# A change to a kernel

A Trainium2 kernel in raw Bass. Each change is traced through the code before it is run; then its result is given, and at the end why.

## The inputs

From the reference program:

~~~python
kernel_name = 'mk_vit_tower_d1_tok_img768_r4_faa3a1'
~~~

The reference program's inputs, by name, type and shape:

~~~text
x: float32 [64, 3, 96, 96]
L0_tok_W: float32 [192, 768]
L0_tok_b: float32 [192]
L0_tok_class_token: float32 [1, 192]
L0_tok_pos_embedding: float32 [37, 192]
L0_attn_Wq: float32 [192, 192]
L0_attn_bq: float32 [192]
L0_attn_Wk: float32 [192, 192]
L0_attn_bk: float32 [192]
L0_attn_Wv: float32 [192, 192]
L0_attn_bv: float32 [192]
L0_ffn_ln1_g: float32 [192]
L0_ffn_ln1_b: float32 [192]
L0_ffn_qkv_w: float32 [192, 576]
L0_ffn_qkv_b: float32 [576]
L0_ffn_proj_w: float32 [192, 192]
L0_ffn_proj_b: float32 [192]
L0_ffn_ln2_g: float32 [192]
L0_ffn_ln2_b: float32 [192]
L0_ffn_gate_w: float32 [192, 8]
L0_ffn_w1: float32 [8, 192, 768]
L0_ffn_b1: float32 [8, 768]
L0_ffn_w2: float32 [8, 768, 192]
L0_ffn_b2: float32 [8, 192]
~~~

## The kernel

This version passes the check below. Parts that the changes do not touch are left out, as marked.

~~~python
import numpy as np
import concourse.bass as bass
from concourse import mybir
from contextlib import ExitStack
IMAGES, CHANNELS, SIDE, PATCH = 64, 3, 96, 16
PER_SIDE = SIDE // PATCH
PATCHES = PER_SIDE * PER_SIDE
TOK = PATCHES + 1
DIM, HEADS = 192, 12
HD = DIM // HEADS
EXPERTS, HID = 8, 768
PIX = CHANNELS * PATCH * PATCH
P = 128
TI = 3
TT = TI * TOK
NT = -(-IMAGES // TI)
TAIL = (IMAGES - (NT - 1) * TI) * TOK
# ... lines 18 to 20 left out
D1 = DIM - P
AUG = D1 + 4
SLOT = 32
SH = P // SLOT
MT = HEADS // SH
VW = HD + 1
# ... lines 27 to 36 left out
XS, W1S, W2S = 16.0, 256.0, 256.0
# ... lines 38 to 41 left out
def inside(t, off):
    return not isinstance(t, int) or 0 <= t + off < NT
def build(nc, x, pos, tok_b, cls, w_emb, wqk_a, wqk_b, wv_a, wv_b, ln1, ln2_g, ln2_b, proj, gate, w1, b1, w2, b2,
          ident_in, aug_in, route_in, tri_in, keep_in, slots, ymoe, out):
    f32 = mybir.dt.float32
    i32, f16 = mybir.dt.int32, mybir.dt.float16
    ALU, ACT, AX = mybir.AluOpType, mybir.ActivationFunctionType, mybir.AxisListType.X
    ctx = ExitStack()
    with ctx:
        def sb(name, shape, dt=f32):
            return ctx.enter_context(nc.sbuf_tensor(name, shape, dt))
        def sem(name):
            return ctx.enter_context(nc.semaphore(name))
        ident = sb("ident", [P, P])
        posbuf = sb("posbuf", [TT, 2 * DIM])
        posb, bias_cls = posbuf[:, 0:DIM], posbuf[:, DIM:2 * DIM]
        wqka = sb("wqka", [P, 2, 2 * MT * P])
        wqkb = sb("wqkb", [P, 2, 2 * MT * P])
# ... lines 60 to 67 stand in the diff
        patches = embbuf[:, 0:2 * GT * KC * TT].rearrange("p (b g c t) -> p b g c t", b=2, g=GT, c=KC)
        wemb = embbuf[:, 2 * GT * KC * TT:].rearrange("p (c d) -> p c d", d=DIM)
        st_a, st_b, st_l = (embbuf[:, i * HID:(i + 1) * HID] for i in range(3))
        st_w2 = embbuf[:, 3 * HID:3 * HID + HC * DIM]
        st_b2 = embbuf[0:2, 3 * HID + HC * DIM:3 * HID + HC * DIM + DIM]
        tmp_l = sb("tmp_l", [D1 + 2, HID], f16)
        tmp_b2 = sb("tmp_b2", [2, DIM], f16)
        w1ah = sb("w1ah", [P, EXPERTS * HID], f16)
        w1al = sb("w1al", [P, EXPERTS * HID], f16)
        w1bh = sb("w1bh", [P, EXPERTS * HID], f16)
        w1bl = sb("w1bl", [D1 + 2, EXPERTS * HID], f16)
        w2h = sb("w2h", [P, EXPERTS * HC * DIM], f16)
        w2l = sb("w2l", [P, EXPERTS * HC * DIM], f16)
        b2hl = sb("b2hl", [2, EXPERTS * DIM], f16)
# ... lines 82 to 85 left out
        rows16 = rows0[:, :, 0:DIM].bitcast(f16)
# ... lines 87 to 92 left out
        xn = sb("xn", [TT, 2, DIM])
        xt_a = sb("xt_a", [P, 2, TT])
        xt_b = sb("xt_b", [AUG, 2, TT])
        qxbuf = sb("qxbuf", [P, 2 * MT * SH * TT])
# ... lines 97 to 106 stand in the diff
        NE = NT * EXPERTS
        first, second, oh, cnt, place, logits = (
            spare[0:TT, i * NE:(i + 1) * NE].rearrange("p (t e) -> p t e", e=EXPERTS) for i in range(6))
        etf = wva[0:1, :, :].rearrange("p l n -> p (l n)")[:, 0:NS * EXPERTS].rearrange(
# ... lines 111 to 116 left out
        RC = {}
        at = 0
        for name, shape in (("iota", (NT, EXPERTS)), ("thr", (EXPERTS, MAXT)), ("tri8", (EXPERTS, EXPERTS)),
                            ("tile", (NS, EXPERTS)), ("dest", (2, NT)), ("outside", (1, NT)), ("valid", (1, NT)),
# ... lines 121 to 127 stand in the diff
        tri = posbuf[:, 0:2 * TT].rearrange("p (a t) -> p a t", a=2)
        h32 = qxbuf[:, 0:HC * ST]
        hh = [qxbuf[:, HC * ST:HC * ST * 3 // 2].bitcast(f16), ptbuf[:, 0:HC * ST // 2].bitcast(f16)]
        hl = [wqkb[:, :, :].rearrange("p l n -> p (l n)")[:, i * HC * ST // 2:(i + 1) * HC * ST // 2].bitcast(f16)
              for i in range(2)]
        xs = [v.rearrange("p (j n) -> p j n", j=SUB)
              for v in (ptbuf[:, HC * ST // 2:HC * ST // 2 + SUB * XW], ktbuf[:, 0:SUB * XW])]
        yg = spare[:, 0:2 * SUB * DIM].rearrange("p (b j d) -> p b j d", b=2, j=SUB)
        xt16 = spare[:, 2 * SUB * DIM:4 * SUB * DIM].bitcast(f16).rearrange("p (b i n) -> p b i n", b=2, i=3)
        xl16 = sb("xl16", [D1 + 2, 2, ST], f16)
        ones16 = sb("ones16", [2, P], f16)
        identh = sb("identh", [P, P], f16)
        dest = sb("dest", [P, 2, SUB], i32)
        fields = sb("fields", [P, NS, SUB, 2])
        psum = ctx.enter_context(nc.psum_tensor("psum", [P, 8, 512], f32))
        bank = [psum[:, i, :] for i in range(5)]
        s_ps = psum[:, 5:8, :]
# ... lines 145 to 151 stand in the diff
        em_done, ea_done = sem("em_done"), sem("ea_done")
# ... lines 153 to 159 stand in the diff
        ot_done, ot_ready, pj_done, x2, resd = (
            sem(n) for n in ("ot_done", "ot_ready", "pj_done", "x2", "resd"))
        nn, nt_done, nt_ready, g_done, logits_in, gchain, gdiff, gexp = (
            sem(n) for n in ("nn", "nt_done", "nt_ready", "g_done", "logits_in", "gchain", "gdiff", "gexp"))
        w_in, w_high, w_low = sem("w_in"), sem("w_high"), sem("w_low")
        ln2_scaled, yn, ync, row_split, row_copied = (
            sem(n) for n in ("ln2_scaled", "yn", "ync", "row_split", "row_copied"))
        tri_loaded = sem("tri_loaded")
        row_high = sem("row_high")
        oh_ready, ranked, routed, cleared, scattered, small_set = (
            sem(n) for n in ("oh_ready", "ranked", "routed", "cleared", "scattered", "small_set"))
        xs_in = [sem("xs_in0"), sem("xs_in1")]
        y_out = [sem("y_out0"), sem("y_out1")]
        tt_done, xe, h_done, gelu, hi_done, split, y_done, y_ev, fields_in = (
# ... lines 174 to 180 stand in the diff
                sp.dma_start(patches[:, p].rearrange("p g c t -> p (g c t)"),
                             x[bass.ds(g, 1), :, :].rearrange("a p n -> (a p) n")).then_inc(x_in[p], 16)
            load_group(0, 0)
            sp.dma_start(ident[:, :], ident_in).then_inc(consts, 16)
            sp.dma_start(wemb[:, :, :], w_emb.rearrange("(c p) d -> p c d", p=P)).then_inc(wemb_in, 16)
            load_group(1, 1)
            for i in range(TI):
                sp.dma_start(posb[i * TOK:(i + 1) * TOK, :], pos).then_inc(consts, 16)
            sp.dma_start(bias_cls, tok_b).then_inc(posb_a, 16)
            sp.wait_ge(posb_a, 16)
            for i in range(TI):
# ... lines 192 to 208 stand in the diff
                for p in range(2):
                    sp.wait_ge(em_done, (g + p - 1) * GT)
                    load_group(g + p, p)
            sp.wait_ge(em_done, (NG - 2) * GT)
# ... lines 213 to 216 left out
            def load_expert(e):
                for dst, src in ((st_a, w1[bass.ds(e, 1), 0:P, :]), (st_b[0:D1], w1[bass.ds(e, 1), P:, :]),
                                 (st_b[D1:P], w1[bass.ds(e, 1), P:, :]), (st_l[0:D1], w1[bass.ds(e, 1), P:, :])):
                    sp.dma_start(dst, src.rearrange("a p n -> (a p) n")).then_inc(w_in, 16)
                for i in range(2):
                    sp.dma_start(st_l[D1 + i:D1 + i + 1], b1[bass.ds(e, 1), :]).then_inc(w_in, 16)
# ... lines 223 to 225 left out
            sp.wait_ge(em_done, NT)
            sp.wait_ge(ea_done, NT)
            sp.dma_start(tri, tri_in).then_inc(tri_loaded, 16)
            load_expert(0)
# ... lines 230 to 235 stand in the diff
            load_slots(0, 0)
            load_slots(1, 1)
            with sp.Fori(2, NS - 1, 2) as s_:
                for p in range(2):
# ... lines 240 to 254 left out
        def _(pe):
            def embed(g, p):
                pe.wait_ge(x_in[p], 8 * (g - p) + 16)
                for j in range(GT):
                    if not isinstance(g, int) or g >= 1:
                        pe.wait_ge(ea_done, g * GT + j - 1)
                    for c in range(KC):
                        last = nc.tensor.matmul(allbanks[6 + j % 2][0:TT, 0:DIM],
                                                patches[:, p, j, c, :], wemb[:, c, :],
                                                start=(c == 0), stop=(c == KC - 1))
                    last.then_inc(em_done, 1)
            pe.wait_ge(consts, CONSTS)
            pe.wait_ge(wemb_in, 16)
            embed(0, 0)
            with pe.Fori(1, NG - 1, 2) as g:
                embed(g, 1)
                embed(g + 1, 0)
            pe.wait_ge(wqkv_in, 64)
            for l in range(2):
                s = L[l]
# ... lines 275 to 283 stand in the diff
                    for o, ps, name in ((0, q_ps, "q_done"), (MT, k_ps, "k_done")):
                        for m in range(MT):
                            c0 = (o + m) * P
                            nc.tensor.matmul(ps[:, m * TT:(m + 1) * TT], wqka[:, l, c0:c0 + P], xt_a[:, p, :],
                                             start=True, stop=False)
                            last = nc.tensor.matmul(ps[:, m * TT:(m + 1) * TT], wqkb[0:AUG, l, c0:c0 + P],
                                                    xt_b[:, p, :], start=False, stop=True)
                        last.then_inc(s[name], 1)
                    if not isinstance(t, int) or t >= 1:
                        pe.wait_ge(s["v_ready"], t)
                    nc.tensor.matmul(v_ps[0:TT, 0:HEADS * VW], xt_a[:, p, :], wva[:, l, :], start=True, stop=False)
                    nc.tensor.matmul(v_ps[0:TT, 0:HEADS * VW], xt_b[:, p, :], wvb[:, l, :], start=False,
                                     stop=True).then_inc(s["v_done"], 1)
                def scores(t, p):
                    pe.wait_ge(s["q_ready"], t + 1)
                    pe.wait_ge(s["k_ready"], t + 1)
                    for m in range(MT):
                        if not isinstance(t, int) or t >= 1:
                            pe.wait_ge(s["exp"], 3 * t - 2 + m)
                        for i in range(SH):
                            last = nc.tensor.matmul(s_ps[0:TT, m, i * TT:(i + 1) * TT], qx[:, p, m, i, :],
                                                    kt[:, p, m, :], start=True, stop=True)
                        last.then_inc(s["s_done"], 1)
                def max_t(t):
                    pe.wait_ge(s["max"], t + 1)
                    for m in range(MT):
                        last = nc.tensor.transpose(m_ps[:, m * TT:(m + 1) * TT], mx[:, m, :], ident[0:TT, 0:TT])
                    last.then_inc(s["mt_done"], 1)
                def scores_t(t, p):
                    pe.wait_ge(s["m_ready"], t + 1)
                    for m in range(MT):
                        nc.tensor.matmul(s_ps[0:TT, m, 0:SH * TT], kt[:, p, m, :],
# ... lines 316 to 328 stand in the diff
                    if inside(t, 1):
                        qkv(t + 1, 1 - p)
                    max_t(t)
                    if inside(t, -1):
                        attend(t - 1, 1 - p)
                    if inside(t, 2):
# ... lines 335 to 342 stand in the diff
                    step(t + 1, 0)
# ... lines 344 to 350 stand in the diff
                    pe.wait_ge(x2, t - 1)
                nc.tensor.matmul(bank[2 + p][0:TT, 0:DIM], xt_a[:, p, :], projw[:, 0, :], start=True, stop=False)
                nc.tensor.matmul(bank[2 + p][0:TT, 0:DIM], xt_b[0:D1 + 1, p, :], projw[0:D1 + 1, 1, :],
                                 start=False, stop=True).then_inc(pj_done, 1)
            def pair(first, second):
# ... lines 356 to 362 left out
                with pe.Fori(2, NT - 3, 2) as t:
# ... lines 364 to 367 left out
            def oproj_t(t, p):
                pe.wait_ge(nn, t + 1)
                if not isinstance(t, int) or t >= 2:
                    pe.wait_ge(ot_ready, t - 1)
                nc.tensor.transpose(bank[p][:, 0:TT], xn[:, p, 0:P], ident[0:TT, 0:TT])
                nc.tensor.transpose(bank[p][0:D1, P:P + TT], xn[:, p, P:DIM], ident[0:TT, 0:TT]).then_inc(ot_done, 1)
            pair(oproj_t, oproj)
            def n_t(t, p):
                pe.wait_ge(yn, t + 1)
                if not isinstance(t, int) or t >= 2:
                    pe.wait_ge(nt_ready, t - 1)
                nc.tensor.transpose(bank[p][:, 0:TT], xn[:, p, 0:P], ident[0:TT, 0:TT])
                nc.tensor.transpose(bank[p][0:D1, P:P + TT], xn[:, p, P:DIM], ident[0:TT, 0:TT]).then_inc(nt_done, 1)
            def n_g(t, p):
                pe.wait_ge(nt_ready, t + 1)
                if not isinstance(t, int) or t >= 2:
                    pe.wait_ge(logits_in, t - 1)
                nc.tensor.matmul(bank[2 + p][0:TT, 0:EXPERTS], xt_a[:, p, :], gatew[:, 0, :], start=True, stop=False)
                nc.tensor.matmul(bank[2 + p][0:TT, 0:EXPERTS], xt_b[0:D1, p, :], gatew[0:D1, 1, :],
# ... lines 387 to 390 left out
            for i in range(2):
                last = nc.tensor.matmul(bank[i][0:TT, 0:NT * EXPERTS], tri[:, i, :],
                                        oh[:, :, :].rearrange("p t e -> p (t e)"), start=True, stop=True)
            last.then_inc(ranked, 1)
            def ps_h(p):
                return psum[:, 3 * p:3 * p + 3, :].rearrange("p b n -> p (b n)")
            ps_t = psum[:, 6, :].bitcast(f16)
            ps_y = psum[:, 7, :]
            def slot_t(s_, p):
                pe.wait_ge(xs_in[p], 8 * (s_ - p) + 16)
                if not isinstance(s_, int) or s_ >= 1:
                    pe.wait_ge(xe, s_)
                for j in range(SUB):
                    x16 = xs[p][:, j, 0:DIM].bitcast(f16)
                    for i in range(3):
                        n = (j * 3 + i) * P
                        last = nc.tensor.transpose(ps_t[:, n:n + P], x16[:, i * P:(i + 1) * P], identh[:, :])
                last.then_inc(tt_done, 1)
            def slot_h(s_, p, w1o):
                pe.wait_ge(xe, s_ + 1)
                if not isinstance(s_, int) or s_ >= 2:
                    pe.wait_ge(gelu, s_ - 1)
                hi_a, hl_b, lo_a = (xt16[:, p, i, :] for i in range(3))
                for c in range(HC):
                    o = ps_h(p)[:, c * ST:(c + 1) * ST]
                    terms = ((w1ah, hi_a, P), (w1ah, lo_a, P), (w1al, hi_a, P), (w1bh, hl_b, P),
                             (w1bl, xl16[:, p, :], D1 + 2))
                    for n, (w, xx, k) in enumerate(terms):
                        last = nc.tensor.matmul(o, w[0:k, bass.ds(w1o + c * P, P)], xx,
                                                start=(n == 0), stop=(n == len(terms) - 1))
                last.then_inc(h_done, 1)
            def slot_y(s_, p, w2o, b2o):
                pe.wait_ge(split, s_ + 1)
                if not isinstance(s_, int) or s_ >= 1:
                    pe.wait_ge(y_ev, s_)
                for c in range(HC):
                    for a, w in ((hh[p], w2h), (hl[p], w2h), (hh[p], w2l)):
                        for j in range(SUB):
                            n = c * ST + j * P
                            nc.tensor.matmul(ps_y[:, j * DIM:(j + 1) * DIM], a[:, n:n + P],
                                             w[:, bass.ds(w2o + c * DIM, DIM)],
                                             start=(c == 0 and j == 0 and a is hh[p] and w is w2h), stop=False,
                                             skip_group_check=True)
                for j in range(SUB):
                    last = nc.tensor.matmul(ps_y[:, j * DIM:(j + 1) * DIM], ones16[:, :], b2hl[:, bass.ds(b2o, DIM)],
                                            start=False, stop=True, skip_group_check=True)
                last.then_inc(y_done, 1)
# ... lines 438 to 449 left out
            def both(s_, p):
                slot_t(s_ + 1, 1 - p)
                h_step(s_, p)
                y_step(s_ - 2, p)
            both(2, 0)
            both(3, 1)
            with pe.Fori(4, NS - 3, 2) as s_:
                both(s_, 0)
                both(s_ + 1, 1)
# ... lines 459 to 466 left out
        def _(dve):
            V = nc.vector
            def emb_add(t, j):
                dve.wait_ge(em_done, t + 1)
                V.tensor_tensor(h[:, bass.ds(t, 1), :].rearrange("p a d -> p (a d)"),
                                allbanks[6 + j][0:TT, 0:DIM], posb, ALU.add).then_inc(ea_done, 1)
                tile_stats(h, t, j, 0, ea_done)
            def tile_stats(src, t, p, which, written):
                after, now = t - 1, t + 1
                if not isinstance(t, int):
# ... lines 477 to 483 left out
                if which != 2 and (not isinstance(t, int) or t >= 2):
                    dve.wait_ge(rstd_in[which], after)
                V.bn_aggr(meanvar[:, which, p, :], stats[:, which, p, :]).then_inc(aggr[which], 1)
            def normalise(src, t, p, which, done):
                dve.wait_ge(rstd_in[which], t + 1)
                V.tensor_scalar(xn[:, p, :], src[:, bass.ds(t, 1), :].rearrange("p a d -> p (a d)"),
                                mean[:, which, bass.ds(t, 1)],
                                rstd[:, which, bass.ds(t, 1)], ALU.subtract, ALU.mult).then_inc(done, 1)
# ... lines 492 to 495 left out
            V.memset(xl16[D1:D1 + 2, :, :], XS).then_inc(small_set, 1)
            dve.wait_ge(zeroed, 3)
            dve.wait_ge(consts, CONSTS)
            V.tensor_tensor(posb, posb, bias_cls, ALU.add).then_inc(posb_ready, 1)
            V.tensor_copy(identh[:, :], ident[:, :]).then_inc(posb_ready, 1)
            dve.wait_ge(posb_ready, 2)
            emb_add(0, 0)
            emb_add(1, 1)
# ... lines 504 to 510 stand in the diff
                                       in1=w1ah[:, bass.ds(e * HID, HID)], op0=ALU.mult, op1=ALU.subtract)
            def low_rest(e):
                dve.wait_ge(w_high, 2 * e + 2)
                V.scalar_tensor_tensor(out=w2l[:, bass.ds(e * (HC * DIM), HC * DIM)], in0=st_w2, scalar=W2S,
                                       in1=w2h[:, bass.ds(e * (HC * DIM), HC * DIM)], op0=ALU.mult,
                                       op1=ALU.subtract)
                V.scalar_tensor_tensor(out=w1bl[:, bass.ds(e * HID, HID)], in0=st_l[0:D1 + 2], scalar=W1S,
                                       in1=tmp_l[:, :], op0=ALU.mult, op1=ALU.subtract)
                V.scalar_tensor_tensor(out=b2hl[:, bass.ds(e * DIM, DIM)], in0=st_b2, scalar=W2S,
                                       in1=tmp_b2[:, :], op0=ALU.mult, op1=ALU.subtract).then_inc(w_low, 1)
            for l in range(2):
                s = L[l]
                src, which = (h, 0) if l == 0 else (xall, 2)
                def block_in(t, p):
                    dve.wait_ge(rstd_in[1], t + 1)
                    V.tensor_scalar(xall[:, bass.ds(t, 1), :].rearrange("p a d -> p (a d)"),
                                    h[:, bass.ds(t, 1), :].rearrange("p a d -> p (a d)"),
                                    mean[:, 1, bass.ds(t, 1)],
                                    rstd[:, 1, bass.ds(t, 1)], ALU.subtract, ALU.mult).then_inc(x0, 1)
                    tile_stats(xall, t, p, 2, x0)
                def ln(t, p):
                    normalise(src, t, p, which, s["xn"])
# ... lines 533 to 544 stand in the diff
                    V.tensor_copy(kt[:, p, :, :].rearrange("p m t -> p (m t)"),
                                  k_ps[:, 0:MT * TT]).then_inc(s["k_ready"], 1)
                def v_ev(t, p):
# ... lines 548 to 555 stand in the diff
                        last = V.tensor_reduce(
                            mx[:, m, :].rearrange("p (i c) -> p i c", c=SLOT)[:, :, 0:1],
                            s_ps[0:TT, m, 0:SH * TT].rearrange("p (i t) -> p i t", t=TT), AX, ALU.max, negate=True)
# ... lines 559 to 570 stand in the diff
                        dve.wait_ge(s["norm"], t + 1)
                        ht_ = h[:, bass.ds(t, 1), :].rearrange("p a d -> p (a d)")
                        V.tensor_tensor(ht_, ht_, onorm[:, :], ALU.add).then_inc(h_in, 1)
                        tile_stats(h, t, p, 1, h_in)
                def start(t, p):
# ... lines 576 to 578 left out
                def finish(t, p):
                    if inside(t, 1):
                        v_ev(t + 1, 1 - p)
                    if inside(t, 2):
                        xt_ev(t + 2, p)
                    if l == 0 and (not isinstance(t, int) or t >= 2):
# ... lines 585 to 589 left out
                def step(t, p):
                    start(t, p)
                    finish(t, p)
                ln(0, 0)
# ... lines 594 to 602 stand in the diff
                with dve.Fori(0, LE) as e:
                    step(4 * e + 3, 1)
                    step(4 * e + 4, 0)
                    start(4 * e + 5, 1)
# ... lines 607 to 617 left out
            def pair(zero, first, second):
# ... lines 619 to 629 left out
                with dve.Fori(2, NT - 3, 2) as t:
# ... lines 631 to 634 left out
            def o_add(t, p):
                dve.wait_ge(pj_done, t + 1)
                xs = xall[:, bass.ds(t, 1), :].rearrange("p a d -> p (a d)")
                V.tensor_tensor(xs, bank[2 + p][0:TT, 0:DIM], xs, ALU.add).then_inc(x2, 1)
# ... lines 639 to 641 left out
            with dve.Fori(2, NT - 1, 2) as t:
# ... lines 643 to 645 left out
            dve.wait_ge(ln2_scaled, 1)
            def n_ln(t, p):
                if not isinstance(t, int) or t >= 2:
# ... lines 649 to 651 left out
                for i, op in enumerate((ALU.mult, ALU.add)):
                    dve.wait_ge(ync, 2 * t + i + 1)
                    V.tensor_tensor(xn[:, p, :], xn[:, p, :], ln2w[:, i, :], op).then_inc((ync, yn)[i], 1)
            def n_low(t, p):
                r = rows16[:, bass.ds(t, 1), :].rearrange("p a n -> p (a n)")
                dve.wait_ge(row_high, t + 1)
                V.tensor_tensor(r[:, DIM:DIM + D1], xn[:, p, P:DIM], r[:, P:DIM], ALU.subtract)
                V.tensor_tensor(r[:, DIM + D1:2 * DIM], xn[:, p, 0:P], r[:, 0:P], ALU.subtract).then_inc(row_split, 1)
            def n_gate(t, p):
                dve.wait_ge(g_done, t + 1)
                V.tensor_scalar(logits[:, bass.ds(t, 1), :].rearrange("p a e -> p (a e)"),
                                bank[2 + p][0:TT, 0:EXPERTS], 1.0 / XS, None, ALU.mult).then_inc(logits_in, 1)
# ... lines 664 to 671 left out
            def find(onehot, top_):
                link(V.tensor_reduce(top_, logits[:, :, :], AX, ALU.max))
                link(V.tensor_tensor(onehot, logits[:, :, :], wide(top_), ALU.is_equal))
                link(V.tensor_scalar(onehot, onehot, -float(EXPERTS), float(EXPERTS), ALU.mult, ALU.add))
                link(V.tensor_tensor(onehot, onehot, rc("iota"), ALU.add))
# ... lines 677 to 680 left out
            link(V.tensor_scalar(second[:, :, :], first[:, :, :], -1.0, 1.0, ALU.mult, ALU.add))
            link(V.tensor_tensor(logits[:, :, :], logits[:, :, :], second[:, :, :], ALU.mult))
            link(V.tensor_scalar(second[:, :, :], first[:, :, :], -3.0e38, None, ALU.mult))
            link(V.tensor_tensor(logits[:, :, :], logits[:, :, :], second[:, :, :], ALU.add))
            find(second[:, :, :], gm[:, 1, :])
            valid = rc("valid").rearrange("p a t -> p (a t)")
            for one_hot in (first, second):
                link(V.tensor_tensor(one_hot[:, :, :], one_hot[:, :, :], wide(valid), ALU.mult))
            V.tensor_tensor(oh[:, :, :], first[:, :, :], second[:, :, :], ALU.add).then_inc(oh_ready, 1)
            V.tensor_tensor(gm[:, 1, :], gm[:, 1, :], gm[:, 0, :], ALU.subtract).then_inc(gdiff, 1)
            dve.wait_ge(gexp, 1)
            link(V.tensor_scalar(gm[:, 0, :], gm[:, 1, :], 1.0, W2S, ALU.add, ALU.mult))
            link(V.reciprocal(gm[:, 0, :], gm[:, 0, :]))
            link(V.tensor_tensor(gm[:, 1, :], gm[:, 1, :], gm[:, 0, :], ALU.mult))
# ... lines 695 to 701 left out
            for e in range(EXPERTS):
                last = V.tensor_tensor_scan(place[:, :, e:e + 1].rearrange("p t a -> p (t a)"),
                                            rc("ones").rearrange("p a t -> p (a t)"),
                                            cnt[:, :, e:e + 1].rearrange("p t a -> p (t a)"), 0.0,
                                            ALU.mult, ALU.add)
            link(last)
# ... lines 708 to 714 left out
            link(V.tensor_reduce(tiles, filled, AX, ALU.add))
            lower = logits[:, 0:EXPERTS, :]
            link(V.tensor_tensor(lower, across(tiles, TT, EXPERTS), rc("tri8"), ALU.mult))
            link(V.tensor_reduce(before, lower, AX, ALU.add))
            link(V.tensor_tensor(through, before, tiles, ALU.add))
            link(V.tensor_scalar(start, before, float(ST), None, ALU.mult))
            link(V.tensor_tensor(place[:, :, :], place[:, :, :], cnt[:, :, :], ALU.subtract))
            link(V.tensor_tensor(place[:, :, :].rearrange(flat), bank[0][0:TT, 0:NT * EXPERTS],
                                 place[:, :, :].rearrange(flat), ALU.add))
            link(V.tensor_tensor(place[:, :, :], place[:, :, :], across(start, TT, NT), ALU.add))
            for i, one_hot in enumerate((first, second)):
                link(V.tensor_tensor(one_hot[:, :, :], one_hot[:, :, :], place[:, :, :], ALU.mult))
                link(V.tensor_reduce(gm[:, 2 + i, :], one_hot[:, :, :], AX, ALU.add))
                link(V.tensor_tensor(pos_i[:, i, :], gm[:, 2 + i, :], rc("outside").rearrange("p a t -> p (a t)"),
                                     ALU.add))
            past = etf[:, :, :]
            link(V.tensor_tensor(past, rc("tile", 1), across(through[0:1], 1, NS), ALU.is_ge))
            link(V.tensor_reduce(etn[:, :], past, AX, ALU.add))
            V.tensor_scalar(etab[:, :], etn[:, :], float(EXPERTS - 1), None, ALU.min).then_inc(routed, 1)
            def split_h(s_, p):
                dve.wait_ge(gelu, s_ + 1)
                if not isinstance(s_, int) or s_ >= 2:
# ... lines 737 to 739 left out
                V.tensor_tensor(hl[p], h32, hh[p], ALU.subtract).then_inc(split, 1)
            def gate_y(s_, p):
                dve.wait_ge(y_done, s_ + 1)
                dve.wait_ge(fields_in, s_ + 1)
                if not isinstance(s_, int) or s_ >= 2:
                    dve.wait_ge(y_out[p], 8 * SUB * (s_ - p))
                V.tensor_scalar(dest[:, p, :], fields[:, bass.ds(s_, 1), :, 1:2].rearrange("p s j a -> p (s j a)"),
                                float(OUTSIDE), None, ALU.add)
                for j in range(SUB):
                    last = V.tensor_scalar(yg[:, p, j, :], psum[:, 7, j * DIM:(j + 1) * DIM],
                                           fields[:, bass.ds(s_, 1), j, 0:1].rearrange("p s a -> p (s a)"),
                                           None, ALU.mult)
                last.then_inc(y_ev, 1)
# ... lines 753 to 758 left out
            with dve.Fori(2, NS - 3, 2) as s_:
# ... lines 760 to 765 left out
            for n, (t0, k, r) in enumerate(CHUNKS):
                dve.wait_ge(back[n], 32)
                V.tensor_tensor(h[0:r, t0:t0 + k, :], h[0:r, t0:t0 + k, :], xall[0:r, t0:t0 + k, :],
                                ALU.add).then_inc(summed, 1)
                dve.wait_ge(summed, n + 1)
                V.tensor_tensor(h[0:r, t0:t0 + k, :], h[0:r, t0:t0 + k, :], oall[0:r, t0:t0 + k, :],
                                ALU.add).then_inc(added, 1)
        @block.scalar
        def _(act):
            A = nc.scalar
            act.wait_ge(zeroed, 3)
            def high_w1(e):
                act.wait_ge(w_in, 16 * PREP * (e + 1))
                act.wait_ge(cleared, 16)
                A.activation(w1ah[:, bass.ds(e * HID, HID)], st_a, ACT.Copy, scale=W1S)
                A.activation(w1bh[:, bass.ds(e * HID, HID)], st_b, ACT.Copy, scale=W1S).then_inc(w_high, 1)
            def high_rest(e):
                act.wait_ge(w_low, e)
                A.activation(w2h[:, bass.ds(e * (HC * DIM), HC * DIM)], st_w2, ACT.Copy, scale=W2S)
                A.activation(tmp_l[:, :], st_l[0:D1 + 2], ACT.Identity, scale=keep_low[0:D1 + 2, 0:1])
                A.activation(tmp_b2[:, :], st_b2, ACT.Identity, scale=keep_low[0:2, 1:2]).then_inc(w_high, 1)
            for l in range(2):
                s = L[l]
                def q_ev(t, p):
                    act.wait_ge(s["q_done"], t + 1)
                    for i in range(SH):
                        last = A.copy(qx[i * SLOT:(i + 1) * SLOT, p, :, i, :],
                                      q_ps[i * SLOT:(i + 1) * SLOT, 0:MT * TT].rearrange("p (m t) -> p m t", t=TT))
                    last.then_inc(s["q_ready"], 1)
                def m_ev(t, p):
                    act.wait_ge(s["mt_done"], t + 1)
                    for i in range(SH):
                        last = A.copy(qx[i * SLOT:i * SLOT + 1, p, :, i, :],
                                      m_ps[i * SLOT:i * SLOT + 1, 0:MT * TT].rearrange("p (m t) -> p m t", t=TT))
                    last.then_inc(s["m_ready"], 1)
# ... lines 801 to 807 stand in the diff
                        q_ev(t + 1, 1 - p)
                    m_ev(t, p)
                    exps(t)
                q_ev(0, 0)
# ... lines 812 to 814 left out
                with act.Fori(0, LE) as e:
# ... lines 816 to 823 left out
            act.wait_ge(L[1]["norm"], NT)
            def o_cp(t, p):
                A.copy(xn[:, p, :], oall[:, bass.ds(t, 1), :].rearrange("p a d -> p (a d)")).then_inc(nn, 1)
            def transposed(t, p, done, used, ready):
                act.wait_ge(done, t + 1)
                if not isinstance(t, int) or t >= 2:
                    act.wait_ge(used, t - 1)
                A.copy(xt_a[:, p, :], bank[p][:, 0:TT])
                A.copy(xt_b[0:D1, p, :], bank[p][0:D1, P:P + TT]).then_inc(ready, 1)
# ... lines 833 to 839 left out
            with act.Fori(2, NT - 3, 2) as t:
# ... lines 841 to 847 left out
            def n_high(t, p):
                act.wait_ge(yn, t + 1)
                A.copy(rows16[:, bass.ds(t, 1), 0:DIM].rearrange("p a n -> p (a n)"), xn[:, p, :]).then_inc(row_high, 1)
# ... lines 851 to 855 left out
            with act.Fori(2, NT - 1, 2) as t:
# ... lines 857 to 859 left out
            A.activation(gm[:, 1, :], gm[:, 1, :], ACT.Exp).then_inc(gexp, 1)
            def slot_ev(s_, p):
                act.wait_ge(tt_done, s_ + 1)
                if not isinstance(s_, int) or s_ >= 2:
                    act.wait_ge(h_done, s_ - 1)
                src = psum[:, 6, :].bitcast(f16)[:, 0:3 * ST].rearrange("p (j i n) -> p i j n", j=SUB, i=3)
                A.copy(xt16[:, p, :, :].rearrange("p i (j n) -> p i j n", j=SUB), src)
                A.copy(xl16[0:D1, p, :].rearrange("p (j n) -> p j n", j=SUB), src[0:D1, 1]).then_inc(xe, 1)
            def hidden(s_, p):
                act.wait_ge(h_done, s_ + 1)
                if not isinstance(s_, int) or s_ >= 1:
                    act.wait_ge(split, s_)
                A.activation(h32, psum[:, 3 * p:3 * p + 3, :].rearrange("p b n -> p (b n)"), ACT.Gelu, scale=1.0 / (XS * W1S)).then_inc(gelu, 1)
# ... lines 873 to 878 left out
            with act.Fori(2, NS - 3, 2) as s_:
# ... lines 880 to 885 left out
        def _(pool):
            pool.memset(half[:, :], -0.5).then_inc(half_set, 1)
            pool.wait_ge(half_set, 1)
            def alone(s_, value):
# ... lines 890 to 897 stand in the diff
                                   ALU.add).then_inc(eps_in[which], 1)
                pool.tensor_copy(mean[:, which, bass.ds(t, 1)], meanvar[:, which, p, 0:1])
# ... lines 900 to 917 stand in the diff
                pool.tensor_tensor(hs, hs, xs, ALU.add).then_inc(resd, 1)
            with pool.Fori(0, NT - 1, 2) as t:
                for p in range(2):
                    deviation(3, t + p, p)
                    residual(t + p)
            with pool.Fori(0, NT) as t:
                alone(row_split, t + 1)
# ... lines 925 to 934 left out
            def take_fields(s_, p):
                alone(xs_in[p], 8 * (s_ - p) + 16)
                pool.tensor_copy(fields[:, bass.ds(s_, 1), :, :].rearrange("p s j a -> p (s j) a"),
                                 xs[p][:, :, DIM:XW]).then_inc(fields_in, 1)
            def scatter_y(s_, p):
                alone(y_ev, s_ + 1)
# ... lines 941 to 950 left out
            with pool.Fori(2, NS - AHEAD - 1, 2) as s_:
# ... lines 952 to 956 left out
def _slots(wa, ba, wb, bb):
    w = np.zeros((DIM + 4, 2, MT, SH, SLOT), np.float32)
    for n, (wm, bm) in enumerate(((wa, ba), (wb, bb))):
        w[:DIM, n, :, :, 4:4 + HD] = wm.reshape(DIM, MT, SH, HD)
        w[DIM, n, :, :, 4:4 + HD] = bm.reshape(MT, SH, HD)
    w[DIM, 1, :, :, 0] = 1.0
    for i in range(TI):
# ... lines 964 to 966 left out
    return w.reshape(DIM + 4, 2 * MT * P)
def _values(wm, bm):
    w = np.zeros((DIM + 4, HEADS, VW), np.float32)
    w[:DIM, :, :HD] = wm.reshape(DIM, HEADS, HD)
    w[DIM, :, :HD] = bm.reshape(HEADS, HD)
    w[DIM, :, HD] = 1.0
    return w.reshape(DIM + 4, HEADS * VW)
def kernel(**inputs):
# ... lines 975 to 982 left out
    def ln(g, b):
        w = np.zeros((P, 4), np.float32)
        w[:, 0], w[:, 1] = g[:P], b[:P]
        w[:D1, 2], w[:D1, 3] = g[P:], b[P:]
# ... lines 987 to 989 left out
    route = np.concatenate([
# ... lines 991 to 998 left out
    keep_low[D1, 0] = 0.0
# ... lines 1000 to 1002 left out
    for i in range(TI):
        aug[1 + i] = np.tile(np.repeat(np.arange(TI) == i, TOK), NT)
    pt = a["x"].reshape(IMAGES, CHANNELS, PER_SIDE, PATCH, PER_SIDE, PATCH).transpose(0, 1, 2, 4, 3, 5)
    px = np.zeros((NT * TI, TOK, PIX), np.float32)
    px[:IMAGES, 1:] = pt.reshape(IMAGES, PATCHES, PIX)
    px = px.reshape(NG, GT, TT, KC, P).transpose(0, 4, 1, 3, 2).reshape(NG, P, GT * KC * TT)
    arrays = {
# ... lines 1010 to 1014 left out
        "ln2_g": np.repeat(a["L0_ffn_ln2_g"].reshape(1, DIM), TT, 0),
        "ln2_b": np.repeat(a["L0_ffn_ln2_b"].reshape(1, DIM), TT, 0),
        "proj": np.concatenate([a["L0_ffn_proj_w"], a["L0_ffn_proj_b"].reshape(1, DIM)]),
        "gate": a["L0_ffn_gate_w"], "w1": a["L0_ffn_w1"], "b1": a["L0_ffn_b1"],
        "w2": a["L0_ffn_w2"], "b2": a["L0_ffn_b2"],
        "ident": np.eye(P, dtype=np.float32), "aug": aug,
        "route": route, "tri": tri, "keep": keep_low,
# ... lines 1022 to 1032 left out
~~~

## The check

Each version is built for the chip and then run in the instruction-level simulator with its race detector on. The run must end, and the outputs must be finite and agree with the reference within bounds. A version can fail by a data race, a semaphore race, a deadlock, NaN or inf, wrong values, a read of memory that it has not written, or a refusal by the build. The simulator fills memory that was never written with NaN and refuses most reads of bytes that still belong to an earlier tile.

## Change 1, to the kernel above

~~~diff
--- before.py
+++ after.py
@@ -60,8 +60,6 @@
         wva = sb("wva", [P, 2, HEADS * VW])
         wvb = sb("wvb", [AUG, 2, HEADS * VW])
         lnw = sb("lnw", [P, 4])
-        ln2w = sb("ln2w", [TT, 2, DIM])
-        projw = sb("projw", [P, 2, DIM])
         gatew = sb("gatew", [P, 2, EXPERTS])
         keep_low = sb("keep_low", [P, 2])
         embbuf = sb("embbuf", [P, 2 * GT * KC * TT + KC * DIM])
@@ -97,10 +95,13 @@
         qx = qxbuf[:, :].rearrange("p (b m i t) -> p b m i t", b=2, m=MT, i=SH)
         ktbuf = sb("ktbuf", [P, 2 * MT * TT])
         kt = ktbuf[:, :].rearrange("p (b m t) -> p b m t", b=2, m=MT)
-        vt = sb("vt", [TT, 2, HEADS, VW])
+        vt = sb("vt", [TT, 2, HEADS, 2 * VW], f16)
         mx = sb("mx", [TT, MT, P])
         ptbuf = sb("ptbuf", [P, HEADS * TT])
-        pt = ptbuf[0:TT, :].rearrange("p (h t) -> p h t", t=TT)
+        pt_high, pt_low = (ptbuf[0:TT, i * HEADS * TT // 2:(i + 1) * HEADS * TT // 2].bitcast(f16).rearrange(
+            "p (h t) -> p h t", t=TT) for i in range(2))
+        pt32 = sb("pt32", [TT, MT, SH * TT])
+        osum = sb("osum", [TT, HEADS, VW])
         rs = sb("rs", [TT, HEADS])
         onorm = sb("onorm", [TT, DIM])
         spare = wqka[:, :, :].rearrange("p l n -> p (l n)")
@@ -121,7 +122,10 @@
                             ("ones", (1, NT))):
             RC[name] = (at, shape)
             at += shape[0] * shape[1]
-        route = sb("route", [TT, at])
+        wqkb_flat = wqkb[:, :, :].rearrange("p l n -> p (l n)")
+        route = wqkb_flat[0:TT, 0:at]
+        projw = wqkb_flat[:, at:at + 2 * DIM].rearrange("p (c d) -> p c d", d=DIM)
+        ln2w = spare[0:TT, 6 * NE:6 * NE + 2 * DIM].rearrange("p (c d) -> p c d", d=DIM)
         def rc(name, rows=TT):
             o, (a, b) = RC[name]
             return route[0:rows, o:o + a * b].rearrange("p (a b) -> p a b", b=b)
@@ -145,7 +149,7 @@
         allbanks = [psum[:, i, :] for i in range(8)]
         v_ps, q_ps, k_ps, o_ps, m_ps = bank
         consts = sem("consts")
-        wemb_in, wqkv_in, late_in = sem("wemb_in"), sem("wqkv_in"), sem("late_in")
+        wemb_in, wqkv_in, late_in, end_in = sem("wemb_in"), sem("wqkv_in"), sem("late_in"), sem("end_in")
         x_in = [sem("x_in0"), sem("x_in1")]
         zeroed, posb_a, posb_ready = sem("zeroed"), sem("posb_a"), sem("posb_ready")
         half_set = sem("half_set")
@@ -153,7 +157,7 @@
         block = ctx.enter_context(nc.Block())
         L = [dict((n, sem(f"{n}_{l}")) for n in (
             "xn", "t_done", "xt", "q_done", "k_done", "v_done", "q_ready", "k_ready",
-            "v_ready", "s_done", "max", "mt_done", "m_ready", "st_done", "exp", "av", "rec", "norm"))
+            "v_ready", "s_done", "max", "mt_done", "m_ready", "st_done", "exp", "low", "av", "v_high", "part", "osum", "rec", "norm"))
             for l in range(2)]
         stat, aggr, eps_in, rstd_in = ([sem(f"{n}{i}") for i in range(4)] for n in ("stat", "aggr", "eps_in", "rstd_in"))
         x0, h_in = sem("x0"), sem("h_in")
@@ -174,7 +178,7 @@
             sem(n) for n in ("tt_done", "xe", "h_done", "gelu", "hi_done", "split", "y_done", "y_ev", "fields_in"))
         back = [sem(f"back{i}") for i in range(len(CHUNKS))]
         summed, added, stored = sem("summed"), sem("added"), sem("stored")
-        CONSTS = 16 * (1 + 2 * TI + 2 + 2)
+        CONSTS = 16 * (1 + 2 * TI + 2 + 1)
         @block.sync
         def _(sp):
             def load_group(g, p):
@@ -192,17 +196,12 @@
                 sp.dma_start(bias_cls[i * TOK:i * TOK + 1, :], cls).then_inc(consts, 16)
             for i in range(2):
                 sp.dma_start(xt_b[D1:AUG, i, :], aug_in[:, 0:TT]).then_inc(consts, 16)
-            sp.dma_start(route[:, :], route_in).then_inc(consts, 16)
             sp.dma_start(keep_low[:, :], keep_in).then_inc(consts, 16)
             sp.dma_start(wqka[:, :, :], wqk_a.rearrange("l p n -> p l n")).then_inc(wqkv_in, 16)
             sp.dma_start(wqkb[0:AUG, :, :], wqk_b.rearrange("l p n -> p l n")).then_inc(wqkv_in, 16)
             sp.dma_start(wva[:, :, :], wv_a.rearrange("l p n -> p l n")).then_inc(wqkv_in, 16)
             sp.dma_start(wvb[:, :, :], wv_b.rearrange("l p n -> p l n")).then_inc(wqkv_in, 16)
             sp.dma_start(lnw[:, :], ln1).then_inc(late_in, 16)
-            sp.dma_start(ln2w[:, 0, :], ln2_g).then_inc(late_in, 16)
-            sp.dma_start(ln2w[:, 1, :], ln2_b).then_inc(late_in, 16)
-            sp.dma_start(projw[:, 0, :], proj[0:P, :]).then_inc(late_in, 16)
-            sp.dma_start(projw[0:D1 + 1, 1, :], proj[P:, :]).then_inc(late_in, 16)
             sp.dma_start(gatew[:, 0, :], gate[0:P, :]).then_inc(late_in, 16)
             sp.dma_start(gatew[0:D1, 1, :], gate[P:, :]).then_inc(late_in, 16)
             with sp.Fori(2, NG - 1, 2) as g:
@@ -230,6 +229,12 @@
             with sp.Fori(1, EXPERTS) as e:
                 sp.wait_ge(w_low, e)
                 load_expert(e)
+            sp.wait_ge(L[1]["v_done"], NT)
+            sp.dma_start(projw[:, 0, :], proj[0:P, :]).then_inc(end_in, 16)
+            sp.dma_start(projw[0:D1 + 1, 1, :], proj[P:, :]).then_inc(end_in, 16)
+            sp.dma_start(ln2w[:, 0, :], ln2_g).then_inc(end_in, 16)
+            sp.dma_start(ln2w[:, 1, :], ln2_b).then_inc(end_in, 16)
+            sp.dma_start(route, route_in).then_inc(end_in, 16)
             def load_slots(s_, p):
                 sp.dma_start(xs[p], slots[bass.ds(s_ * ST, ST), :].rearrange("(j p) n -> p j n", p=P)).then_inc(xs_in[p], 16)
             sp.wait_ge(scattered, 16 * 2 * NT)
@@ -275,9 +280,9 @@
                 def tr(t, p):
                     pe.wait_ge(s["xn"], t + 1)
                     if not isinstance(t, int) or t >= 1:
-                        pe.wait_ge(s["xt"], t)
-                    nc.tensor.transpose(o_ps[:, 256:256 + TT], xn[:, p, 0:P], ident[0:TT, 0:TT])
-                    nc.tensor.transpose(o_ps[0:D1, 384:384 + TT], xn[:, p, P:DIM],
+                        pe.wait_ge(s["v_ready"], t)
+                    nc.tensor.transpose(v_ps[:, 256:256 + TT], xn[:, p, 0:P], ident[0:TT, 0:TT])
+                    nc.tensor.transpose(v_ps[0:D1, 384:384 + TT], xn[:, p, P:DIM],
                                         ident[0:TT, 0:TT]).then_inc(s["t_done"], 1)
                 def qkv(t, p):
                     pe.wait_ge(s["xt"], t + 1)
@@ -316,13 +321,16 @@
                                          qx[:, p, m, :, :].rearrange("p i t -> p (i t)"),
                                          start=True, stop=True).then_inc(s["st_done"], 1)
                 def attend(t, p):
-                    pe.wait_ge(s["exp"], 3 * t + 3)
+                    pe.wait_ge(s["low"], 3 * t + 3)
                     pe.wait_ge(s["v_ready"], t + 1)
                     if not isinstance(t, int) or t >= 1:
                         pe.wait_ge(s["norm"], t)
                     for hd in range(HEADS):
-                        last = nc.tensor.matmul(o_ps[0:TT, hd * VW:(hd + 1) * VW], pt[:, hd, :], vt[:, p, hd, :],
-                                                start=True, stop=True)
+                        c = hd * 2 * VW
+                        nc.tensor.matmul(o_ps[0:TT, c:c + 2 * VW], pt_high[:, hd, :], vt[:, p, hd, :],
+                                         start=True, stop=False, skip_group_check=True)
+                        last = nc.tensor.matmul(o_ps[0:TT, c + VW:c + 2 * VW], pt_low[:, hd, :], vt[:, p, hd, 0:VW],
+                                                start=False, stop=True, skip_group_check=True)
                     last.then_inc(s["av"], 1)
                 def step(t, p):
                     scores(t, p)
@@ -335,8 +343,8 @@
                         tr(t + 2, p)
                     scores_t(t, p)
                 tr(0, 0)
+                qkv(0, 0)
                 tr(1, 1)
-                qkv(0, 0)
                 step(0, 0)
                 with pe.Fori(1, NT - 4, 2) as t:
                     step(t, 1)
@@ -344,7 +352,8 @@
                 for t in range(NT - 3, NT):
                     step(t, t % 2)
                 attend(NT - 1, 1)
-            pe.wait_ge(late_in, 16 * 7)
+            pe.wait_ge(late_in, 16 * 3)
+            pe.wait_ge(end_in, 16 * 5)
             def oproj(t, p):
                 pe.wait_ge(ot_ready, t + 1)
                 if not isinstance(t, int) or t >= 2:
@@ -504,7 +513,7 @@
             with dve.Fori(2, NT - 1, 2) as t:
                 emb_add(t, 0)
                 emb_add(t + 1, 1)
-            dve.wait_ge(late_in, 16 * 7)
+            dve.wait_ge(late_in, 16 * 3)
             def low_w1(e):
                 dve.wait_ge(w_high, 2 * e + 1)
                 V.scalar_tensor_tensor(out=w1al[:, bass.ds(e * HID, HID)], in0=st_a, scalar=W1S,
@@ -533,12 +542,12 @@
                 def xt_ev(t, p):
                     dve.wait_ge(s["t_done"], t + 1)
                     if l == 0:
-                        V.tensor_copy(xt_a[:, p, :], o_ps[:, 256:256 + TT])
-                        V.tensor_copy(xt_b[0:D1, p, :], o_ps[0:D1, 384:384 + TT]).then_inc(s["xt"], 1)
+                        V.tensor_copy(xt_a[:, p, :], v_ps[:, 256:256 + TT])
+                        V.tensor_copy(xt_b[0:D1, p, :], v_ps[0:D1, 384:384 + TT]).then_inc(s["xt"], 1)
                     else:
-                        V.tensor_scalar(xt_a[:, p, :], o_ps[:, 256:256 + TT], lnw[:, 0:1], lnw[:, 1:2],
+                        V.tensor_scalar(xt_a[:, p, :], v_ps[:, 256:256 + TT], lnw[:, 0:1], lnw[:, 1:2],
                                         ALU.mult, ALU.add)
-                        V.tensor_scalar(xt_b[0:D1, p, :], o_ps[0:D1, 384:384 + TT], lnw[0:D1, 2:3],
+                        V.tensor_scalar(xt_b[0:D1, p, :], v_ps[0:D1, 384:384 + TT], lnw[0:D1, 2:3],
                                         lnw[0:D1, 3:4], ALU.mult, ALU.add).then_inc(s["xt"], 1)
                 def k_ev(t, p):
                     dve.wait_ge(s["k_done"], t + 1)
@@ -548,8 +557,11 @@
                     dve.wait_ge(s["v_done"], t + 1)
                     if not isinstance(t, int) or t >= 2:
                         dve.wait_ge(s["av"], t - 1)
-                    V.tensor_copy(vt[:, p, :, :].rearrange("p h d -> p (h d)"),
-                                  v_ps[0:TT, 0:HEADS * VW]).then_inc(s["v_ready"], 1)
+                    v = v_ps[0:TT, 0:HEADS * VW].rearrange("p (h d) -> p h d", d=VW)
+                    V.tensor_scalar(vt[:, p, :, 0:VW], v, XS, None, ALU.mult).then_inc(s["v_high"], 1)
+                    dve.wait_ge(s["v_high"], t + 1)
+                    V.scalar_tensor_tensor(out=vt[:, p, :, VW:2 * VW], in0=v, scalar=XS, in1=vt[:, p, :, 0:VW],
+                                           op0=ALU.mult, op1=ALU.subtract).then_inc(s["v_ready"], 1)
                 def maxes(t):
                     for m in range(MT):
                         dve.wait_ge(s["s_done"], 3 * t + m + 1)
@@ -559,12 +571,16 @@
                     last.then_inc(s["max"], 1)
                 def take(t, p):
                     dve.wait_ge(s["av"], t + 1)
-                    o = o_ps[0:TT, 0:HEADS * VW].rearrange("p (h d) -> p h d", d=VW)
-                    V.reciprocal(rs[:, :], o[:, :, HD:VW].rearrange("p h a -> p (h a)")).then_inc(s["rec"], 1)
+                    o = o_ps[0:TT, 0:HEADS * 2 * VW].rearrange("p (h d) -> p h d", d=2 * VW)
+                    V.tensor_copy(osum[:, :, :], o[:, :, VW:2 * VW]).then_inc(s["part"], 1)
+                    dve.wait_ge(s["part"], t + 1)
+                    V.tensor_tensor(osum[:, :, :], o[:, :, 0:VW], osum[:, :, :], ALU.add).then_inc(s["osum"], 1)
+                    dve.wait_ge(s["osum"], t + 1)
+                    V.reciprocal(rs[:, :], osum[:, :, HD:VW].rearrange("p h a -> p (h a)")).then_inc(s["rec"], 1)
                     dve.wait_ge(s["rec"], t + 1)
                     tile = (onorm[:, :] if l == 0 else
                             oall[:, bass.ds(t, 1), :].rearrange("p a d -> p (a d)"))
-                    V.tensor_tensor(tile.rearrange("p (h d) -> p h d", d=HD), o[:, :, 0:HD],
+                    V.tensor_tensor(tile.rearrange("p (h d) -> p h d", d=HD), osum[:, :, 0:HD],
                                     rs[:, :].rearrange("p (h a) -> p h a", a=1).to_broadcast([TT, HEADS, HD]),
                                     ALU.mult).then_inc(s["norm"], 1)
                     if l == 0:
@@ -594,9 +610,9 @@
                 ln(1, 1)
                 xt_ev(0, 0)
                 ln(2, 0)
-                xt_ev(1, 1)
                 k_ev(0, 0)
                 v_ev(0, 0)
+                xt_ev(1, 1)
                 step(0, 0)
                 for t in range(1, 3):
                     step(t, t % 2)
@@ -801,7 +817,10 @@
                 def exps(t):
                     for m in range(MT):
                         act.wait_ge(s["st_done"], 3 * t + m + 1)
-                        A.activation(pt[:, m * SH:(m + 1) * SH, :].rearrange("p h t -> p (h t)"),
+                        if not isinstance(t, int) or t >= 1:
+                            act.wait_ge(s["low"], 3 * t - 2 + m)
+                        A.activation(pt32[:, m, :], s_ps[0:TT, m, 0:SH * TT], ACT.Exp, scale=HD ** -0.5)
+                        A.activation(pt_high[:, m * SH:(m + 1) * SH, :].rearrange("p h t -> p (h t)"),
                                      s_ps[0:TT, m, 0:SH * TT], ACT.Exp, scale=HD ** -0.5).then_inc(s["exp"], 1)
                 def step(t, p):
                     if inside(t, 1):
@@ -890,8 +909,6 @@
                 value = value if isinstance(value, int) else pool.to_reg(value)
                 pool.wait_ge(half_set, 1)
                 pool.wait_ge(s_, value)
-            pool.wait_ge(late_in, 16 * 7)
-            pool.tensor_scalar(ln2w[:, :, :], ln2w[:, :, :], XS, None, ALU.mult).then_inc(ln2_scaled, 1)
             def deviation(which, t, p):
                 alone(aggr[which], t + 1)
                 pool.tensor_scalar(vareps[:, which, p:p + 1], meanvar[:, which, p, 1:2], EPS, None,
@@ -900,18 +917,32 @@
                 alone(eps_in[which], t + 1)
                 pool.tensor_tensor(rstd[:, which, bass.ds(t, 1)], vareps[:, which, p:p + 1], half[:, :],
                                    ALU.pow).then_inc(rstd_in[which], 1)
-            def both(t, p):
-                deviation(2, t, p)
-                deviation(1, t + 1, 1 - p)
+            def low(l, t):
+                for m in range(MT):
+                    alone(L[l]["exp"], 3 * t + m + 1)
+                    pool.tensor_tensor(pt_low[:, m * SH:(m + 1) * SH, :].rearrange("p h t -> p (h t)"), pt32[:, m, :],
+                                       pt_high[:, m * SH:(m + 1) * SH, :].rearrange("p h t -> p (h t)"),
+                                       ALU.subtract).then_inc(L[l]["low"], 1)
+            def first_layer(t, p):
+                deviation(2, t - 2, p)
+                deviation(1, t - 1, 1 - p)
+                low(0, t)
             with pool.Fori(0, NT - 1, 2) as t:
                 deviation(0, t, 0)
                 deviation(0, t + 1, 1)
+            low(0, 0)
             deviation(1, 0, 0)
-            with pool.Fori(0, NT - 3, 2) as t:
-                both(t, 0)
-                both(t + 1, 1)
-            both(NT - 2, 0)
+            low(0, 1)
+            with pool.Fori(2, NT - 1, 2) as t:
+                first_layer(t, 0)
+                first_layer(t + 1, 1)
+            deviation(2, NT - 2, 0)
+            deviation(1, NT - 1, 1)
             deviation(2, NT - 1, 1)
+            with pool.Fori(0, NT) as t:
+                low(1, t)
+            pool.wait_ge(end_in, 16 * 5)
+            pool.tensor_scalar(ln2w, ln2w, XS, None, ALU.mult).then_inc(ln2_scaled, 1)
             def residual(t):
                 alone(x2, t + 1)
                 hs, xs = (v[:, bass.ds(t, 1), :].rearrange("p a d -> p (a d)") for v in (h, xall))
~~~

### Trace

1. The diff in order.
- `ln2w`, `projw` and `route` lose their own tensors.
- `vt` becomes fp16 `[TT,2,12,34]`. `ptbuf` is split into fp16 `pt_high` and `pt_low`. `pt32` and `osum` are new.
- `route` and `projw` become views of `wqkb`. `ln2w` becomes a view of `spare`, which is `wqka`.
- New semaphores: `end_in`, and per layer `low`, `v_high`, `part`, `osum`.
- `CONSTS` drops by 16. `late_in` drops to 3 DMAs. Five DMAs move behind `L[1]["v_done"]`.
- Transposes move from `o_ps` to `v_ps`, with a changed wait.
- `attend` uses two fp16 matmuls per head. The PE and DVE prologues are reordered.
- `v_ev` and `take` are split. `exps` writes twice. Pool gains `low` and a new layer-0 schedule.

2. Sizes: TI=3, TT=111, NT=22, MT=3, SH=4, VW=17. `ptbuf` has 12*111=1332 words. The halves are 0:666 and 666:1332, each 1332 fp16 elements, or 12x111. The `v_ps` bank holds v in 0:204 and transposes in 256:367 and 384:495, below 512. `o_ps` uses 12*34=408 columns. `pt32[:, m, :]` has 444 columns, equal to 4 heads. All shapes agree.

3. Space: added are `pt32` 3*444*4=5328 bytes and `osum` 816. `vt` stays at 1632. Removed are `ln2w` 1536, `projw` 1536 and `route` at*4. The printed widths of `route` depend on NS and MAXT, whose lines are left out, as do other tensors. The total cannot be formed; growth is at most a few KiB less the table.

4. View bounds: `spare` is 2*2*3*128=1536 columns. `6*NE` = 1056, plus 384 = 1440, so `ln2w` is clear of the six routing tables at 0:1056. In `wqkb`, `projw` starts at `at` and so does not overlap `route`; a plausible `at` is far below 1152.

5. Who still reads `wqka` and `wqkb` when the five DMAs land? SP waits `L[1]["v_done"]` at 22. The increment sits on the v matmul, issued after all q and k matmuls of tile 21. The Trainium skill's TensorE page states that matmuls start and complete in program order, so every weight read is over.

6. Who reads the new data? PE: `pe.wait_ge(end_in, 16 * 5)` precedes `projw`, and five DMAs give 80. Pool waits for the same 80 before scaling `ln2w`. DVE reads `ln2w` and `rc(...)` after `dve.wait_ge(ln2_scaled, 1)`, which follows Pool's wait, so `route` is covered as well. Later `hl` and `xt16` overwrite these views only in the slot phase, whose input is gated by `scattered`, after routing.

7. Counts. `consts`: ident 1, pos 3, cls 3, aug 2, keep 1 = 10 DMAs. `CONSTS` = 16*(1+6+2+1) = 160. `late_in`: `lnw` and two `gatew` = 48, as both printed waits ask.

8. The `v_ps` bank. Does `tr(t+2)` write while DVE reads v(t+1)? It waits `v_ready` >= t+2, set by the last read of `v_ev(t+1)`. Does the v matmul of `qkv(t+1)` meet `xt_ev(t+1)`? `qkv` waits `xt` >= t+2. First trips: `tr(0)`, `qkv(0)` waits `xt` 1, `tr(1)` waits `v_ready` 1; DVE runs `xt_ev(0)`, `ln(2)`, `k_ev(0)`, `v_ev(0)`, `xt_ev(1)`. The orders match. At layer 1, `tr(0)` has no `v_ready` wait, but PE has passed `attend(21)`, which waited for `v_ready` 22 of layer 0.

9. `attend` accumulation. The first matmul, `start=True`, writes c:c+34 and sets the bits. The second, `start=False`, adds on c+17:c+34. The next head's start clears bank bits, yet the earlier head is finished, and clearing leaves data. Nothing else uses `o_ps` within the layers now. Result: high*high in the first half, high*low plus low*high in the second; `take` sums both. The XS factor 16 also scales the ones column, so the division removes it. Operands are fp16 on both sides.

10. Overwrites of `pt`. `exps(t)` writes `pt_high` after `st_done` of t, which PE issues after `attend(t-1)`. It overwrites `pt32[m]` after `low` >= 3t-2+m, which is exactly `low(t-1)` block m: 3(t-1)+m+1. `low(t)` writes `pt_low` after `exp`, itself behind `attend(t-1)`. In layer 1 at t=0, PE is already past `attend(21)`, which waited for `low` 66. The `exp` increment is on the second activation; ScalarE's queue is strict FIFO, so the first has gone before.

11. `v_ev`: `vt[p]` is rewritten after `av` >= t-1, so `attend(t-2)` has ended. The high half is read back behind `v_high`. `take`: the copy, sum, reciprocal and product are chained by `part`, `osum` and `rec`. Each instruction takes one PSUM input. The next copy into `osum` follows `av`, whose `attend` waited for `norm`. Pool's `low` touches SBUF only, which its lack of PSUM access requires.

12. Pool order. Deviation 1 runs for 0, then t-1 = 1..20, then 21. Deviation 2 runs for 0..19, 20, 21. `low(0)` runs for 0, 1, 2..21. The old relative order of deviations 2 and 1 remains, so the missing `which == 2` wait in `tile_stats` still rests on `rstd_in[1]`.

13. Can Pool stall `low(t)` in a circle? At t=2 it first needs deviation 2 of tile 0 and deviation 1 of tile 1, hence `take(1)`, `av` 2, `attend(1)`, `low(1)`, which is issued earlier. Nothing printed on that path needs `low(2)`. At t=21 the same holds with `low(20)`. In layer 1 no deviation intervenes.

14. Does the new `v_ready` wait of `tr` clash with the expert work? `scores_t(t)` now depends on `v_ev(t+1)` in `finish(t)`. DVE issues `start(4e+5)` and probably an expert pass before `finish`. A circle would need ACT to issue the matching `high_` work only after `exps(4e+5)`. Both placements lie in lines left out, so this stays open and supports no failure.

15. Forecast: no printed line yields a fault. The riskiest new access is the reuse of `wqka` and `wqkb` for `ln2w`, `projw` and `route`, closed by `sp.wait_ge(L[1]["v_done"], NT)` and the `end_in` waits. The remaining risks are a hidden deadlock around the expert work and the unseen space total. A pass is expected.

Verdict before the run: it passes the check (chance of passing: 76 in 100).

### Result

The version passed the check.

## Why change 1 passed

A near version failed with a data race:

~~~text
PsumBankConflict: PSUM bank conflict (core 0): PE WRITE(psum) and the earlier DVE READ(psum) both use PSUM bank 0, partitions 0-31, and nothing orders them: the earlier instruction is DVE instruction #80 and engine PE is only synchronized with DVE instructions through #77.
Prior Instruction I-3245 : DVE TensorCopy out=[dt.float32@xt_b_set+111:[[222, 64], [1, 111]]] in=[dt.float32@psum_set+384:[[4096, 64], [1, 111]]]  update:S[xt_0]++1
[cut]
~~~

From that version to this one:

~~~diff
--- before.py
+++ after.py
@@ -281,5 +281,5 @@
                     pe.wait_ge(s["xn"], t + 1)
                     if not isinstance(t, int) or t >= 1:
-                        pe.wait_ge(s["xt"], t)
+                        pe.wait_ge(s["v_ready"], t)
                     nc.tensor.transpose(v_ps[:, 256:256 + TT], xn[:, p, 0:P], ident[0:TT, 0:TT])
                     nc.tensor.transpose(v_ps[0:D1, 384:384 + TT], xn[:, p, P:DIM],
@@ -344,6 +344,6 @@
                     scores_t(t, p)
                 tr(0, 0)
+                qkv(0, 0)
                 tr(1, 1)
-                qkv(0, 0)
                 step(0, 0)
                 with pe.Fori(1, NT - 4, 2) as t:
@@ -611,7 +611,7 @@
                 xt_ev(0, 0)
                 ln(2, 0)
-                xt_ev(1, 1)
                 k_ev(0, 0)
                 v_ev(0, 0)
+                xt_ev(1, 1)
                 step(0, 0)
                 for t in range(1, 3):
~~~

The fragile place is PSUM bank 0. `v_ps` now holds both the v product (columns 0:204) and the transposes (256:367, 384:495), so disjoint columns give no protection. By the PSUM page's rule, engines must be kept apart by bank and quadrant.

The near version issued `tr(0)`, `tr(1)`, `qkv(0)`. `qkv(0)` waits only for `xt` at 1, yet its v matmul writes bank 0 while `xt_ev(1)` may still read columns 384:495. The message shows that read: DVE #80, output at `xt_b_set+111`, so slot 1. PE is synchronized through #77, which fits the end of `xt_ev(0)`, followed by `ln(2)` and the two instructions of `xt_ev(1)`. The PE write is not named; it is likely the v matmul of `qkv(0)`.

Here `qkv(0)` precedes `tr(1)`, and `tr` waits `pe.wait_ge(s["v_ready"], t)`. `tr(1)` therefore follows `v_ev(0)`, and the next v matmul waits `xt` at 2, after `xt_ev(1)`. In the steady state `tr(t+2)` waits for `v_ev(t+1)`, where the old `xt` wait left that read unordered (not run alone).

DVE must take `v_ev(0)` before `xt_ev(1)`. In the old order `xt_ev(1)` would wait for `tr(1)`, which waits for `v_ev(0)`: a circle (not run).

On a chip. No chip run of this version is shown, and a pass in the simulator leaves that open.

The trace in hindsight. The forecast was right. Step 8 decided it: it paired `tr(t+2)` with `v_ev(t+1)`, the v matmul with `xt_ev(t+1)`, and replayed the prologue. Step 15 nevertheless named the weight views as the riskiest access, where the near run shows bank 0.

Step 11 is false in "whose `attend` waited for `norm`" for layer 1, tile 0: the wait stands only for t >= 1. There `v_ready` of layer 1, issued on DVE behind the last `take` of layer 0, gives the order. Its "Each instruction takes one PSUM input" is also loose: the reciprocal and the product in `take` now read only `osum` and `rs` in SBUF, so the true statement is at most one.

Step 4's "a plausible `at`" was a guess and step 14 rested on left-out lines. The pass settles the space, the view bounds and the feared circle around the expert work in the simulator.

To carry over. When transposes move into a PSUM bank that another matmul also fills, order every write there behind the last read by the other engine, whatever the columns, and replay the prologue on both queues, where a wait for one tile may not cover the read of the next.
